# A change to a kernel

A Trainium2 kernel in raw Bass. Each change is traced through the code before it is run; then its result is given, and at the end why.

## The inputs

From the reference program:

~~~python
kernel_name = 'mk_gnn_preln_d4_gnn_r8_1c03f0'
~~~

The reference program's inputs, by name, type and shape:

~~~text
x: float32 [12500, 64]
src: int32 [200000]
dst: int32 [200000]
edge_attr_32: float32 [200000, 32]
edge_type_16: int32 [200000]
L0_gnn_weight: float32 [16, 64, 64]
L0_gnn_h_bias: float32 [64]
L0_gnn_loop_weight: float32 [64, 64]
L1_gnn_W: float32 [64, 128]
L1_gnn_b: float32 [64]
L2_gnn_W1: float32 [160, 128]
L2_gnn_b1: float32 [128]
L2_gnn_W2: float32 [128, 64]
L2_gnn_b2: float32 [64]
L2_gnn_Wn: float32 [64, 64]
L2_gnn_bn: float32 [64]
L3_gnn_u: float32 [256, 64]
L3_gnn_W1: float32 [96, 128]
L3_gnn_b1: float32 [128]
L3_gnn_W2: float32 [192, 64]
L3_gnn_b2: float32 [64]
~~~

## The kernel

This version passes the check below. Parts that the changes do not touch are left out, as marked.

~~~python
from contextlib import ExitStack
import concourse.bass as bass
from concourse import mybir
F32 = mybir.dt.float32
BF16 = mybir.dt.bfloat16
I32 = mybir.dt.int32
ALU = mybir.AluOpType
ACT = mybir.ActivationFunctionType
AX = mybir.AxisListType
DVE_ENGINE = mybir.EngineType.DVE
SP_ENGINE = mybir.EngineType.SP
ACT_ENGINE = mybir.EngineType.Activation
PE_ENGINE = mybir.EngineType.PE
P = 128
D = 64
FE = 32
H = 128
RELS = 16
DEG = D + FE
N = 12500
E = 200000
KW = 7
BLK = P * KW
NB = -(-N // BLK)
# ... lines 25 to 27 left out
TILES = 4
GE = P * TILES
PER = 8
SLOTS = 4
ITERS = -(-E // (GE * PER))
G = ITERS * PER
CH = -(-G // P)
# ... lines 35 to 38 left out
F8 = mybir.dt.float8e4
# ... lines 40 to 58 left out
DENSE_1 = 312
DENSE_EDGES = DENSE_1 * GE
DENSE_CH = -(-DENSE_1 // P)
HI = NPAD // P
PIECES, PIECE = 4, 25
CUTS = 2
HALF_ROWS = 50
UNIT_COLS = 10
WIDEST = 7
STRIP_COLS = 128
HOT_END = HI * WIDEST
HOT_W = HOT_END + (2 * HALF_ROWS - HI) * WIDEST
# ... lines 71 to 73 left out
TABLE_ROWS = DENSE_EDGES // ROW_STEP + SPARE_ROWS
PACKED = (TABLE_ROWS - 1) * ROW_STEP + P
# ... lines 76 to 81 stand in the diff
    for cols, shapes in PANEL_STRIPS:
        panels.append((cols, len(shapes), node, at))
        for shape in shapes:
# ... lines 85 to 98 left out
PANELS, STRIPS, FRAMES, RUNS, DENSE_NODES, COUNT_TILES, TABLE = lay_out()
def make_units():
    units, ends = [], []
    for strip, (_, _, begin, end) in enumerate(STRIPS):
# ... lines 103 to 110 left out
UNITS, STRIP_UNITS = make_units()
TILE_WIDTH = [width for width, tiles, _, _ in FRAMES for _ in range(tiles)]
UNIT_TILES = [held[-1][3] + held[-1][1] for _, held in UNITS]
QUADS = -(-COUNT_TILES // TILES)
LIST_CH = -(-COUNT_TILES // P)
CHECKED = STRIP_UNITS[0]
SEQUENCE = list(range(len(PANELS)))[::-1]
SPANS = ((29, 8), (72, 16), (116, 24), (164, 32), (201, 40), (242, 48), (290, 56), (335, 64), (380, 72), (384, 80),
         (G, P))
# ... lines 120 to 122 left out
def gnn_program(nc, x, src, dst, edge_attr, edge_type, w_rel, b_rel, w_loop, w_sum, b_sum,
# ... lines 124 to 131 left out
    counts = nc.dram_tensor("counts", [TABLE], F8).ap()
    packed = nc.dram_tensor("packed", [PACKED], I32).ap()
    list_table = nc.dram_tensor("list_table", [TABLE_ROWS, P], I32).ap()
    with ExitStack() as ctx:
        def sb(name, shape, dt=F32, scope=ctx):
            return scope.enter_context(nc.sbuf_tensor(name, shape, dt))
        held = []
        def sem(name):
            held.append(nc.alloc_semaphore(name=name))
            return held[-1]
# ... lines 142 to 146 left out
        acc = sb("acc", [P, ACC_W])
        rel_dst = sb("rel_dst", [P, (G + PER) * TILES])
        idx_src = sb("idx_src", [P, (G + PER) * TILES], I32)
# ... lines 150 to 153 left out
        control = [{n: sb(f"{n}{t}", [1, w], I32) for n, w in (("last", 1), ("last_block", 1), ("outs", 1), ("runs", 1),
                                                              ("first", 1), ("first_block", 1),
                                                              ("schedule", NB + 1))} for t in range(2)]
# ... lines 157 to 163 left out
        ident = sb("ident", [P, P])
# ... lines 165 to 174 left out
        layer0 = ExitStack()
        idx_rel = sb("idx_rel", [P, (G + PER) * TILES], I32, layer0)
        low_key = sb("low_key", [P, LIST_CH * P], BF16, layer0)
        frame_key = sb("frame_key", [P, LIST_CH * P], F32, layer0)
        count_iota = sb("count_iota", [P, HI * WIDEST], F16, layer0)
# ... lines 180 to 187 stand in the diff
            end_phase()
            first_nodes(nc, sem, xs, w0_parts, rel_table, ident, locals())
            end_phase()
        env = locals()
# ... lines 192 to 195 left out
        for layer in range(4):
# ... lines 197 to 201 left out
def setup(nc, sem, env):
    x, src, dst, edge_type = env["x"], env["src"], env["dst"], env["edge_type"]
    xs, ident, iota, ident_bf = env["xs"], env["ident"], env["iota"], env["ident_bf"]
# ... lines 205 to 207 left out
    w_edge, acc, base_row, passes = env["w_edge"], env["acc"], env["base_row"], env["passes"]
# ... lines 209 to 218 left out
    lists_ready = sem("setup_lists_ready")
# ... lines 220 to 229 left out
    with ExitStack() as scope:
        def sb(name, shape, dt=F32):
            return scope.enter_context(nc.sbuf_tensor(name, shape, dt))
# ... lines 233 to 243 stand in the diff
        all_in = sb("all_in", [P, 1])
        low_end, high_end = ACC_W - DENSE_CH * GE - 3 * LIST_CH * P, ACC_W - DENSE_CH * GE
        packed_i = acc[:, high_end:ACC_W].bitcast(I32).rearrange("p (c e) -> p c e", c=DENSE_CH)
# ... lines 247 to 250 left out
        group_of = sb("group_of", [P, CH])
        span = sb("span", [P, CH])
        lowest = sb("lowest", [P, CH])
# ... lines 254 to 263 left out
        row_ps = scope.enter_context(nc.psum_tensor("row_ps", [P, 512], F32))
# ... lines 265 to 272 left out
        idx_src, idx_rel, rel_dst = env["idx_src"], env["idx_rel"], env["rel_dst"]
        count_iota, control, ordered, masked = (env["count_iota"], env["control"], env["ordered"],
                                                env["masked"])
        list_cols = env["list_cols"]
        packed, list_table = env["packed"], env["list_table"]
# ... lines 278 to 285 stand in the diff
                nc.gpsimd.memset(raw_dst[:, CH - 1, :], int(PAD_DST)).then_inc(zeroed, 1)
                nc.gpsimd.memset(raw_src[:, CH - 1, :], 0).then_inc(zeroed, 1)
                nc.gpsimd.memset(raw_typ[:, CH - 1, :], 0).then_inc(zeroed, 1)
# ... lines 289 to 298 left out
                nc.gpsimd.iota(iteration[:, :].rearrange("b (i g) -> b i g", g=PER), [[1, ITERS], [0, PER]],
                               base=1, channel_multiplier=0,
# ... lines 301 to 385 left out
            def _(dve):
                done = [0]
                def link(ins):
                    done[0] += 1
                    ins.then_inc(chain, 1)
                    dve.wait_ge(chain, done[0])
# ... lines 392 to 423 left out
                link(nc.vector.tensor_copy(first_wide[:, :, :],
                                           first[:, 0:DENSE_CH].unsqueeze(2).to_broadcast([P, DENSE_CH, P])))
                dve.sem_inc(firsts_ready, 1)
# ... lines 427 to 433 stand in the diff
                link(nc.vector.tensor_tensor(inside[:, :, :], off_f[:, :, :], spread(span), ALU.is_lt))
                link(nc.vector.scalar_tensor_tensor(out=inside[:, :, :], in0=off_f[:, :, :], scalar=0.0,
# ... lines 436 to 441 stand in the diff
                link(nc.vector.tensor_scalar(all_in[:, :], sum_ps[:, 0:1], float(E), None, ALU.is_equal))
                link(nc.vector.scalar_tensor_tensor(out=fast[:, :], in0=sum_ps[:, 1:2], scalar=0.0,
                                                    in1=all_in[:, :], op0=ALU.is_equal, op1=ALU.mult))
# ... lines 445 to 449 left out
                link(nc.vector.tensor_scalar(base_f[:, :], first[:, :], fast[:, 0:1], None, ALU.mult))
                link(nc.vector.tensor_copy(base_wide[:, :, :],
# ... lines 452 to 457 stand in the diff
                                                    in1=w0_parts[:, 0, :], op0=ALU.mult, op1=ALU.subtract))
                link(nc.vector.tensor_copy(w0_parts[:, 1, :], w0[:, :]))
                nc.vector.tensor_tensor(w0_parts[:, 2, :], w0[:, :], w0_parts[:, 1, :], ALU.subtract)
# ... lines 461 to 465 left out
                link(nc.vector.tensor_copy(first_row[:, :], search_ps[:, 0:DENSE_1]))
                dve.wait_ge(turned, len(lists) + 1)
# ... lines 468 to 473 stand in the diff
                nc.vector.tensor_reduce(ready[:, :], iteration[:, :], AX.X, ALU.max).then_inc(ready_made, 1)
                dve.wait_ge(turned, len(lists) + 3)
# ... lines 476 to 480 left out
                dve.wait_ge(turned, len(lists) + 4)
# ... lines 482 to 485 left out
            def _(pe):
# ... lines 487 to 496 left out
                for n, (to, laid, c) in enumerate(lists):
                    if n >= 4:
                        pe.wait_ge(evacuated, n - 3)
                    if c == 0:
# ... lines 501 to 512 stand in the diff
                    last.then_inc(turned, 1)
                turn_rows()
                for c in range(CH):
# ... lines 516 to 519 left out
                for half in range(2):
                    nc.tensor.transpose(w_ps[0:D, half * D:(half + 1) * D],
                                        w_sum_raw[:, half * D:(half + 1) * D],
                                        ident[0:D, 0:D]).then_inc(turned, 1)
# ... lines 524 to 527 left out
            def _(act):
                act.wait_ge(edges_loaded, 9 * 16)
# ... lines 530 to 540 stand in the diff
                            bias=float(-P) if to is rel_dst else 0.0)
                    nc.scalar.copy(
                        to[:, c * GE:c * GE + groups * TILES].rearrange("p (g u) -> p u g", u=TILES),
                        turned_lists[:, :, 0:groups]).then_inc(evacuated, 1)
# ... lines 545 to 548 left out
    link(nc.vector.tensor_copy(control["last"][:, :], last_f[0:1, :]))
# ... lines 550 to 553 left out
    link(nc.vector.tensor_scalar(control["first"][:, :], ordered[0:1, :], float(ITERS - 1), None, ALU.mult))
# ... lines 555 to 557 left out
def first_nodes(nc, sem, xs, w0_parts, table, ident, env):
    step = sem("first_step")
# ... lines 560 to 564 left out
    high_ready = sem("first_high_ready")
# ... lines 566 to 572 left out
    groups_found = sem("first_groups_found")
    places_found = sem("first_places_found")
    acc, dst, list_table = env["acc"], env["dst"], env["list_table"]
    list_cols, list_group, frame_key = env["list_cols"], env["list_group"], env["frame_key"]
    first_row = env["first_row"]
    table_stored, lists_in = env["table_stored"], env["lists_in"]
# ... lines 579 to 587 stand in the diff
        def sb(n, shape, dt=F32):
            return scope.enter_context(nc.sbuf_tensor("first_" + n, shape, dt))
        def ps(n, shape):
            return scope.enter_context(nc.psum_tensor("first_" + n, shape, F32))
        mean = sb("mean", [P, KW])
        rstd = sb("rstd", [P, KW])
        xc = sb("xc", [P, KW, D])
# ... lines 595 to 597 left out
        rows = [sb(f"rows{k}", [P, RELS * D]) for k in range(KW)]
        group_i = sb("group_i", [P, LIST_CH], I32)
        below = acc[:, 0:LIST_CH * DENSE_1].rearrange("p (c g) -> p c g", c=LIST_CH)
        place_f = sb("place_f", [P, LIST_CH])
        place_i = sb("place_i", [P, LIST_CH], I32)
        group_rows = acc[:, 0:LIST_CH * GE].bitcast(I32).rearrange("p (c e) -> p c e", c=LIST_CH)
# ... lines 604 to 606 left out
        row_ps = [ps(f"row_ps{i}", [P, 1024]) for i in range(2)]
        with nc.Block() as block:
# ... lines 609 to 647 left out
            def _(act):
# ... lines 649 to 657 left out
                def copy_rows(b, s, more):
                    for k in range(KW):
# ... lines 660 to 666 left out
                        nc.scalar.copy(rows[k][:, :], row_ps[slot][:, :]).then_inc(rows_copied, 1)
# ... lines 668 to 672 left out
                copy_rows(NB - 2, 0, True)
                copy_rows(NB - 1, 1, False)
# ... lines 675 to 704 stand in the diff
                dve.sem_inc(low_ready, 1)
                def linker(at):
                    done = [0]
                    def link(ins):
                        done[0] += 1
                        ins.then_inc(step, 1)
                        dve.wait_ge(step, at + done[0])
                    return link
                def normalise(b, s, at):
                    xb = xs[:, bass.ds(b, 1), :].rearrange("p a (k f) -> p (a k) f", k=KW)
# ... lines 715 to 786 left out
            def _(sp):
                to = table.rearrange("(b k p r) f -> b k p (r f)", p=P, k=KW, r=RELS)
                for k in range(KW):
                    sp.sem_inc(stored[k], 16)
                with sp.Fori(0, NB) as b:
                    for k in range(KW):
                        sp.wait_ge(rows_copied, b * KW + k + 3)
                        sp.dma_start(to[bass.ds(b, 1), k].rearrange("a p f -> (a p) f"),
                                     rows[k][:, :]).then_inc(stored[k], 16)
                for k in range(KW):
                    sp.wait_ge(stored[k], 16 * NB + 16)
# ... lines 798 to 804 stand in the diff
def layer_phase(nc, sem, layer, env):
    name = f"layer{layer}_"
    mlp = layer == 2
    final = layer == 3
    dense = layer in (1, 3)
    build = layer == 0
    nxt = layer + 1
    paired = nxt in (1, 3)
    acc = env["acc"]
# ... lines 814 to 818 left out
    ident, ident_bf, iota = env["ident"], env["ident_bf"], env["iota"]
    xs, rel_dst, edge_attr, out = env["xs"], env["rel_dst"], env["edge_attr"], env["out"]
    counts, keep = env["counts"], env["keep"]
    list_cols, lists_in = env["list_cols"], env["lists_in"]
    low_key, frame_key, count_iota = env["low_key"], env["frame_key"], env["count_iota"]
    control = env["control"][0 if layer == 0 else 1]
# ... lines 825 to 831 stand in the diff
    PARTS = 11
    PART_STEPS = (((0,), (), (1, 2, 3, 4), (), (5, 6), (7, 8), (9, 10)) if dense else
# ... lines 834 to 836 left out
    first_step = {}
    for b in range(NB - 1):
        if not dense:
            first_step[b] = BLOCK_ENDS[b] - FIRST * PER
        else:
            ready = 0
            for k, n in enumerate(SEQUENCE):
                cols, held, node, _ = PANELS[n]
# ... lines 845 to 865 left out
    acc_added = sem(name + "acc_added")
    cleared = sem(name + "cleared")
    shifted = sem(name + "shifted")
    if layer in (0, 2):
# ... lines 870 to 879 left out
    if build:
        ones_ready = sem(name + "ones_ready")
# ... lines 882 to 888 left out
        evacuated = sem(name + "evacuated")
        counts_stored = [sem(name + f"counts_stored{j}") for j in range(2)]
# ... lines 891 to 896 stand in the diff
        piece_done = sem(name + "piece_done")
        low_copied = sem(name + "low_copied")
# ... lines 899 to 927 left out
    with ExitStack() as scope:
        def sb(n, shape, dt=F32):
            return scope.enter_context(nc.sbuf_tensor(name + n, shape, dt))
        def ps(n, shape=(P, 512), dt=F32):
            return scope.enter_context(nc.psum_tensor(name + n, list(shape), dt))
        if mlp:
# ... lines 934 to 940 stand in the diff
            sum_ps = [ps(f"sum_ps{i}") for i in range(2)]
            window_iota = ps("window_iota")[:, 0:P]
# ... lines 943 to 950 left out
        else:
            sum_ps = [ps(f"sum_ps{i}") for i in range(2)]
            window_iota = ps("window_iota")[:, 0:P]
        stage_rows = {0: D, 1: DEG + 1, 2: H, 3: DEG + 1}[layer]
        stage = sb("stage", [P, BLK])
        mean = sb("mean", [P, KW])
        rstd = sb("rstd", [P, KW])
        if not final:
            xc = sb("xc", [P, KW, D])
# ... lines 960 to 964 left out
        rows = sb("rows", [P, KW, D + 2 * H]) if nxt == 2 else None
        zero_rows = sb("zero_rows", [P, H]) if nxt == 2 else None
        post_ps = ps("post_ps")
        own_ps = post_ps
        ht_ps = ps("ht_ps") if mlp else post_ps
        row_ps = [ps(f"row_ps{i}")[:, 0:D + 2 * H] for i in range(2)] if nxt == 2 else None
        out_w = D + 1 if nxt == 2 else D
        stores = 1 if final else 2
        steps = {0: 9, 1: 12, 2: 10, 3: 1}[layer]
        halves = [range(0, 4), range(4, KW)]
        out_blocks = out[0:(NB - 1) * BLK, :].rearrange("(b k p) f -> b p k f", p=P, k=KW)
# ... lines 976 to 983 stand in the diff
            cover = sb("cover", [P, -(-LIST_CH // TILES)])
            ones = sb("ones", [P, P])
            last_f = sb("last_f", [P, 1])
            unit_ps = [ps(f"unit_ps{i}", (P, 1024)) for i in range(2)]
            cert_ps, cover_ps = unit_ps[0][:, 0:1], unit_ps[0][:, 1:2]
# ... lines 989 to 996 stand in the diff
            units_before, u, spent = [0], 0, 0
            for q in range(NG):
                share_by = min(max(q + 1 - BEGIN, 0), END - BEGIN)
# ... lines 1000 to 1011 left out
        if dense:
            RING = 3
# ... lines 1014 to 1060 left out
        with nc.Block() as block:
# ... lines 1062 to 1091 left out
            def _(sp):
# ... lines 1093 to 1147 left out
                def load_piece(s):
# ... lines 1149 to 1151 left out
                    of = counts[at:at + held * P * HI * cols].rearrange("(s p w) -> p s w", s=held, p=P)
# ... lines 1153 to 1156 left out
                def load_pairs(s):
                    of = slice(-(-s * PIECE // KW), min(-(-(s + 1) * PIECE // KW), NB))
# ... lines 1159 to 1163 left out
                        if s < RING:
                            load_piece(s)
# ... lines 1166 to 1175 stand in the diff
                            load_attr(NIT, first, q + SLOTS - NG, None)
                        for k in stored_at.get(q, []):
# ... lines 1178 to 1219 left out
                sp.sem_inc(branch_begun, 1)
            @block.scalar
            def _(act):
                if mlp:
                    act.sem_inc(flip_ready, 1)
                act.sem_inc(stored, 16 * stores)
                if layer == 0:
                    act.sem_inc(attr_ready, SLOTS)
# ... lines 1228 to 1233 stand in the diff
                    act.sem_inc(rows_copied, 2)
                def place_attr(n, g):
                    j = g % SLOTS
                    act.wait_ge(attr_in[g], n * 16 + 16)
# ... lines 1238 to 1243 stand in the diff
                    nc.scalar.copy(attr_t[g % 2][:, :], attr_ps)
                    nc.scalar.copy(sel_t[g % 2][:, :], sel_ps).then_inc(flip_ready, 1)
# ... lines 1246 to 1248 left out
                def relu(n, g):
                    act.wait_ge(pre_added, n * PER + g + DONE)
                    nc.scalar.activation(msg[g][:, :, :], msg[g][:, :, :], ACT.Relu).then_inc(relu_ready, 1)
                def take_keys(m):
                    of = CHUNKS[m]
                    at = slice(of[0] * P, (of[-1] + 1) * P)
                    act.wait_ge(keys_turned, 2 * m + 1)
                    nc.scalar.activation(low_key[:, at], unit_ps[m % 2][:, 0:len(of) * P], ACT.Copy,
                                         bias=-1.0).then_inc(keys_out, 1)
# ... lines 1258 to 1358 left out
                if build:
                    place_attr(0, 0)
# ... lines 1361 to 1366 stand in the diff
                            evacuate(u)
                        if q in parts_at:
# ... lines 1369 to 1406 left out
            def _(dve):
                nc.vector.tensor_scalar(window_iota, iota[:, :], masked[:, 0:1], None, ALU.add).then_inc(shifted, 1)
                if layer == 0:
                    nc.vector.memset(stage[D:D + 1, :], 1.0)
                if nxt == 2:
                    nc.vector.memset(ht[D:DEG + 1, :], 0.0).then_inc(ht_zeroed, 1)
                    dve.wait_ge(ht_zeroed, 1)
                if not final:
                    nc.vector.memset(ht[D:D + 1, :], 1.0)
# ... lines 1416 to 1426 stand in the diff
                                          post_ps[:, 0:DEG + 1]).then_inc(fold_copied, 1)
                    dve.wait_ge(folded, 1)
                    nc.vector.tensor_copy(wp3a[:, 0:D], post_ps[0:DEG + 1, 128:128 + D]).then_inc(fold_ready, 1)
                    dve.wait_ge(fold_ready, 1)
                nc.vector.memset(acc[0:sums, :], 0.0).then_inc(cleared, 1)
                dve.sem_inc(acc_added, 2)
# ... lines 1433 to 1459 left out
                def edges(n, p, i):
# ... lines 1461 to 1469 left out
                    else:
                        select(n, i, 0)
                        bases = load_bases(DVE_ENGINE, p, i * PER)
                        for t in range(PER):
                            if t + 1 < PER:
# ... lines 1475 to 1480 stand in the diff
                    at = slice(of[0], of[-1] + 1)
                    if m == 0:
                        dve.wait_ge(lists_in, 16 * LIST_CH)
                    if m >= 2:
                        dve.wait_ge(keys_turned, 2 * (m - 1))
                    def link(ins):
                        unpacks[0] += 1
                        ins.then_inc(unpack_step, 1)
                        dve.wait_ge(unpack_step, unpacks[0])
                    raw = frame_key[:, of[0] * P:(of[-1] + 1) * P].bitcast(I32).rearrange("p (c e) -> p c e", c=n)
                    hi, lo, node = [room_of(m, t, I32)[:, 0:n, :] for t in range(3)]
                    rel, inside, key = [room_of(m, t, F32)[:, 0:n, :] for t in range(3, 6)]
# ... lines 1493 to 1574 left out
                    def link(ins):
                        done[0] += 1
                        ins.then_inc(step, 1)
                        dve.wait_ge(step, m * steps + done[0])
# ... lines 1579 to 1664 left out
                if mlp:
                    for q in range(3):
                        select_group(q)
                    for q in range(LAST_STEP):
# ... lines 1669 to 1678 left out
                        if q in parts_at:
                            if parts_at[q][0][0] == 0:
                                dve.wait_ge(acc_added, min(q, NG) + 2)
                            node_parts(*parts_at[q])
                if build:
                    unpacks, checks, certs = [0], [0], [0]
                    select_group(0)
                    for q in range(NG):
                        if q % PER == 0:
# ... lines 1688 to 1693 stand in the diff
                        check_to(units_before[q + 1])
                        if q in parts_at:
                            if parts_at[q][0][0] == 0:
                                dve.wait_ge(acc_added, q + 2)
# ... lines 1698 to 1736 left out
                if mlp:
                    first = nc.s_assert_within(load_first(dve), min_val=0, max_val=ITERS - 1,
                                               skip_runtime_bounds_check_because="the table holds iterations")
                    for g in range(3):
                        select(NIT, first, g)
                run(dve, DVE_ENGINE, edges, nodes, next_window)
            @block.tensor
# ... lines 1744 to 1750 stand in the diff
                    nc.tensor.matmul(post_ps[0:DEG + 1, 128:128 + D], sq[:, :, :].rearrange(
                        "p k f -> p (k f)")[:, 0:DEG + 1], wp3b[:, :], start=True, stop=True).then_inc(folded, 1)
                    pe.wait_ge(fold_ready, 1)
                if mlp:
                    pe.sem_inc(flipped, SLOTS)
                    pe.sem_inc(pre_ready, SLOTS)
# ... lines 1757 to 1776 left out
                def sum_up(n, g, span=P):
# ... lines 1778 to 1786 left out
                    rows = 2 * D if dense else sums
# ... lines 1788 to 1791 left out
                def edges(n, p, i):
                    for t in range(PER):
                        if mlp:
# ... lines 1795 to 1800 stand in the diff
                    if m >= 2:
                        pe.wait_ge(keys_out, 2 * (m - 1))
# ... lines 1803 to 1807 left out
                def count_unit(u):
                    _, held = UNITS[u]
# ... lines 1810 to 1905 left out
                    hidden(NIT, 0)
                if build:
# ... lines 1908 to 1913 stand in the diff
                                count_unit(u)
                        if q in parts_at:
# ... lines 1916 to 1933 left out
def kernel(**inputs):
# ... lines 1935 to 1940 left out
    for name in _INS:
        a = _np.ascontiguousarray(inputs[name])
        arrays[f"in_{name}_dram"] = a
        args.append(nc.dram_tensor(f"in_{name}_dram", a.shape, _mybir.dt.from_np(a.dtype),
# ... lines 1945 to 1949 left out
~~~

## The check

Each version is built for the chip and then run in the instruction-level simulator with its race detector on. The run must end, and the outputs must be finite and agree with the reference within bounds. A version can fail by a data race, a semaphore race, a deadlock, NaN or inf, wrong values, a read of memory that it has not written, or a refusal by the build. The simulator fills memory that was never written with NaN and refuses most reads of bytes that still belong to an earlier tile.

## Change 1, to the kernel above

~~~diff
--- before.py
+++ after.py
@@ -76,6 +76,7 @@
 NO_NODE = 1 << 16
 BLOCK_ENDS = (107, 151, 184, 212, 237, 259, 279, 298, 316, 333, 349, 364, 379)
 COUNT_MAX = 15.5
+EARLY, EARLY_NODES = 24, 64
 HIGH = 4096.0
 def lay_out():
     panels, strips, frames, runs, node, tile, at = [], [], [], [], 0, 0, 0
@@ -180,8 +181,13 @@
         list_cols = sb("list_cols", [P, 3, LIST_CH], F32, layer0)
         list_group = sb("list_group", [P, LIST_CH], F32, layer0)
         first_row = sb("first_row", [P, DENSE_1], F32, layer0)
+        early_room = sb("early_room", [P, HALF_ROWS * STRIP_COLS], F32, layer0)
+        early_x = early_room[:, 0:EARLY * TILES * D].rearrange("p (g u f) -> p g u f", g=EARLY, u=TILES)
+        rel_key = sb("rel_key", [P, EARLY * TILES], F32, layer0)
+        early_row = sb("early_row", [1, EARLY], I32, layer0)
         table_stored = nc.alloc_semaphore(name="table_stored")
         lists_in = nc.alloc_semaphore(name="lists_in")
+        early_in = nc.alloc_semaphore(name="early_in")
         with ExitStack() as early:
             w0_parts = sb("w0_parts", [P, 3, D + RELS * D], BF16, early)
             setup(nc, sem, locals())
@@ -233,11 +239,13 @@
         raw_dst = sb("raw_dst", [P, CH, GE], I32)
         raw_src = sb("raw_src", [P, CH, GE], I32)
         raw_typ = sb("raw_typ", [P, CH, GE], I32)
-        dst_f = sb("dst_f", [P, CH, GE])
-        src_f = sb("src_f", [P, CH, GE])
+        dst_f, src_f, inside = [env["early_room"][:, t * CH * GE:(t + 1) * CH * GE].rearrange("p (c e) -> p c e", c=CH)
+                                for t in range(3)]
         row_f = sb("row_f", [P, CH, GE])
         off_f = sb("off_f", [P, CH, GE])
-        inside = sb("inside", [P, CH, GE])
+        key_f = sb("key_f", [P, 1, GE])
+        typ_f = sb("typ_f", [P, 1, GE])
+        late = sb("late", [P, 1])
         first = sb("first", [P, CH])
         base_f = sb("base_f", [P, CH])
         in_span = sb("in_span", [P, 2])
@@ -278,8 +286,9 @@
         table_stored, first_row = env["table_stored"], env["first_row"]
         passes_f, ordered_row, spare = env["passes_f"], env["ordered_row"], env["spare"]
         fast = ordered[0]
+        rel_key, early_row = env["rel_key"], env["early_row"]
         lists = ([(idx_src, src_f, c) for c in range(CH)] + [(idx_rel, row_f, c) for c in range(CH)]
-                 + [(rel_dst, off_f, c) for c in range(CH)])
+                 + [(rel_dst, off_f, c) for c in range(CH)] + [(rel_key, key_f, 0)])
         with nc.Block() as block:
             @block.gpsimd
             def _(pool):
@@ -427,7 +436,7 @@
                 def spread(t):
                     return t[:, :].unsqueeze(2).to_broadcast([P, CH, GE])
                 link(nc.vector.tensor_tensor(off_f[:, :, :], dst_f[:, :, :], spread(first), ALU.subtract))
-                dve.wait_ge(lists_ready, 2)
+                dve.wait_ge(lists_ready, 3)
                 nc.vector.scalar_tensor_tensor(out=row_f[:, :, :], in0=src_f[:, :, :], scalar=float(RELS),
                                                in1=row_f[:, :, :], op0=ALU.mult,
                                                op1=ALU.add).then_inc(lists_ready, 1)
@@ -436,6 +445,11 @@
                                                     in1=inside[:, :, :], op0=ALU.is_ge, op1=ALU.mult))
                 link(nc.vector.tensor_reduce(in_span[:, 0:1], inside[:, :, :], AX.XY, ALU.add))
                 link(nc.vector.tensor_tensor(lowest[:, :], first[:, :], lowest[:, :], ALU.is_lt))
+                link(nc.vector.tensor_scalar(late[:, :], group_of[:, 0:1], float(EARLY), None, ALU.is_lt))
+                link(nc.vector.scalar_tensor_tensor(out=late[:, :], in0=first[:, 0:1],
+                                                    scalar=float(EARLY_NODES - P // RELS), in1=late[:, :],
+                                                    op0=ALU.is_gt, op1=ALU.mult))
+                link(nc.vector.tensor_tensor(lowest[:, 0:1], lowest[:, 0:1], late[:, :], ALU.max))
                 link(nc.vector.tensor_reduce(in_span[:, 1:2], lowest[:, :], AX.X, ALU.max))
                 dve.sem_inc(span_ready, 1)
                 dve.wait_ge(span_summed, 1)
@@ -452,6 +466,10 @@
                                            base_f[:, :].unsqueeze(2).to_broadcast([P, CH, NB])))
                 nc.vector.tensor_tensor(off_f[:, :, :], dst_f[:, :, :], spread(base_f),
                                         ALU.subtract).then_inc(lists_ready, 1)
+                dve.wait_ge(lists_ready, 5)
+                nc.vector.scalar_tensor_tensor(out=key_f[:, :, :], in0=off_f[:, 0:1, :], scalar=float(RELS),
+                                               in1=typ_f[:, :, :], op0=ALU.mult,
+                                               op1=ALU.add).then_inc(lists_ready, 1)
                 dve.wait_ge(loaded, 16 * LOADS)
                 link(nc.vector.tensor_scalar(w0_parts[:, 0, :], w0[:, :], 1.0 / HIGH, None, ALU.mult))
                 link(nc.vector.scalar_tensor_tensor(out=w0[:, :], in0=w0[:, :], scalar=1.0 / HIGH,
@@ -468,6 +486,8 @@
                 link(nc.vector.tensor_copy(base_row[:, :], row_ps[0:1, 0:CH * P]))
                 nc.vector.tensor_scalar(ordered_row[:, :], row_ps[0:1, 0:CH * P], spare[0:1, 0:1], None, ALU.add)
                 nc.vector.memset(base_row[:, G:G + PER], P)
+                nc.vector.tensor_scalar(early_row[:, :], row_ps[0:1, 0:EARLY], float(RELS),
+                                        float((EARLY_NODES - P // RELS) * RELS), ALU.mult, ALU.min)
                 link(nc.vector.scalar_tensor_tensor(out=iteration[:, :], in0=row_ps[0:NB, 0:G],
                                                     scalar=block_end[0:NB, 0:1], in1=iteration[:, :],
                                                     op0=ALU.is_lt, op1=ALU.mult))
@@ -501,12 +521,14 @@
                         if to is idx_src:
                             pe.wait_ge(lists_ready, 1)
                         if to is idx_rel:
-                            pe.wait_ge(lists_ready, 3)
+                            pe.wait_ge(lists_ready, 4)
+                        if to is rel_key:
+                            pe.wait_ge(lists_ready, 6)
                         if to is rel_dst:
                             pe.wait_ge(span_ready, 1)
                             nc.tensor.matmul(sum_ps[:, 0:2], ones[:, :], in_span[:, :], start=True,
                                              stop=True).then_inc(span_summed, 1)
-                            pe.wait_ge(lists_ready, 4)
+                            pe.wait_ge(lists_ready, 5)
                     view = laid[:, c, :].rearrange("g (p u) -> g u p", u=TILES)
                     for u in range(TILES):
                         last = nc.tensor.transpose(turn_ps[n % 4][:, u * P:(u + 1) * P], view[:, u, :], ident[:, :])
@@ -530,11 +552,12 @@
                 nc.scalar.copy(dst_f[:, :, :], raw_dst[:, :, :]).then_inc(dst_ready, 1)
                 nc.scalar.copy(src_f[:, :, :], raw_src[:, :, :]).then_inc(lists_ready, 1)
                 nc.scalar.copy(row_f[:, :, :], raw_typ[:, :, :]).then_inc(lists_ready, 1)
+                nc.scalar.copy(typ_f[:, :, :], raw_typ[:, 0:1, :]).then_inc(lists_ready, 1)
                 for n, (to, _, c) in enumerate(lists):
                     act.wait_ge(turned, n + 1)
                     turned_lists = turn_ps[n % 4][:, :].rearrange("p (u g) -> p u g", u=TILES)
-                    groups = min(P, G - c * P)
-                    if c == 0:
+                    groups = EARLY if to is rel_key else min(P, G - c * P)
+                    if c == 0 and to is not rel_key:
                         nc.scalar.activation(
                             to[:, G * TILES:(G + PER) * TILES].rearrange("p (g u) -> p u g", u=TILES),
                             turned_lists[:, :, 0:PER], ACT.Copy,
@@ -579,9 +602,7 @@
     SEARCH = 4
     SEARCHES = [range(c, min(c + SEARCH, LIST_CH)) for c in range(0, LIST_CH, SEARCH)]
     groups_in = [sem(f"first_groups_in{i}") for i in range(len(SEARCHES))]
-    GROUPS_FROM, GROUPS_EACH = 2, 3
-    FOUND_IN = 6 + len(SEARCHES)
-    FETCHED = 6
+    AHEAD = 28
     STEPS = 9
     NORM_STEPS = 8
     with ExitStack() as scope:
@@ -675,30 +696,27 @@
             @block.gpsimd
             def _(pool):
                 lists = frame_key[:, :].bitcast(I32).rearrange("p (c e) -> p c e", c=LIST_CH)
-                fetched = 0
-                for b in range(NB):
-                    pool.wait_ge(high_ready, b + 1)
-                    if b == GROUPS_FROM:
-                        pool.wait_ge(groups_found, 1)
-                    if b >= GROUPS_FROM:
-                        of = dst[0:E // GE * GE].rearrange("(g e) -> g e", e=GE)
-                        begun = (b - GROUPS_FROM) * GROUPS_EACH
-                        for c in range(begun, min(begun + GROUPS_EACH, LIST_CH)):
-                            nc.gpsimd.indirect_dma_start(
-                                group_rows[:, c, :], None, of,
-                                bass.IndirectOffsetOnAxis(ap=group_i[:, c:c + 1], axis=0)
-                            ).then_inc(groups_in[c // SEARCH], 16)
-                    if b < FOUND_IN:
-                        continue
-                    if b == FOUND_IN:
-                        pool.wait_ge(places_found, 1)
-                        pool.wait_ge(table_stored, 16)
-                    for c in range(fetched, min(fetched + FETCHED, LIST_CH)):
+                x, idx_src, early_x = env["x"], env["idx_src"], env["early_x"]
+                def gather_x(tiles):
+                    for t in tiles:
                         nc.gpsimd.indirect_dma_start(
-                            lists[:, c, :], None, list_table,
-                            bass.IndirectOffsetOnAxis(ap=place_i[:, c:c + 1], axis=0)).then_inc(lists_in, 16)
-                    fetched = min(fetched + FETCHED, LIST_CH)
-                assert fetched == LIST_CH
+                            early_x[:, t // TILES, t % TILES, :], None, x,
+                            bass.IndirectOffsetOnAxis(ap=idx_src[:, t:t + 1], axis=0)).then_inc(env["early_in"], 16)
+                gather_x(range(AHEAD))
+                pool.wait_ge(groups_found, 1)
+                of = dst[0:E // GE * GE].rearrange("(g e) -> g e", e=GE)
+                for c in range(LIST_CH):
+                    nc.gpsimd.indirect_dma_start(
+                        group_rows[:, c, :], None, of,
+                        bass.IndirectOffsetOnAxis(ap=group_i[:, c:c + 1], axis=0)
+                    ).then_inc(groups_in[c // SEARCH], 16)
+                gather_x(range(AHEAD, EARLY * TILES))
+                pool.wait_ge(places_found, 1)
+                pool.wait_ge(table_stored, 16)
+                for c in range(LIST_CH):
+                    nc.gpsimd.indirect_dma_start(
+                        lists[:, c, :], None, list_table,
+                        bass.IndirectOffsetOnAxis(ap=place_i[:, c:c + 1], axis=0)).then_inc(lists_in, 16)
             @block.vector
             def _(dve):
                 dve.sem_inc(own_added, 1)
@@ -798,7 +816,8 @@
 def norm_steps(nc, link, xb, mean, var, xc, sq):
     link(nc.vector.tensor_reduce(mean, xb, AX.X, ALU.add))
     link(nc.vector.tensor_scalar(mean, mean, 1.0 / D, None, ALU.mult))
-    link(nc.vector.tensor_tensor(xc[:, :, :], xb, mean.unsqueeze(2).to_broadcast([P, KW, D]), ALU.subtract))
+    link(nc.vector.tensor_tensor(xc[:, :, :], xb, mean.unsqueeze(2).to_broadcast(list(xb.shape)),
+                                 ALU.subtract))
     link(nc.vector.tensor_tensor(sq[:, :, :], xc[:, :, :], xc[:, :, :], ALU.mult))
     link(nc.vector.tensor_reduce(var, sq[:, :, :], AX.X, ALU.add))
     link(nc.vector.tensor_scalar(var, var, 1.0 / D, EPS, ALU.mult, ALU.add))
@@ -825,7 +844,7 @@
     ordered, masked = (env["ordered"][0 if layer == 0 else 1], env["masked"][0 if layer == 0 else 1])
     width = H if mlp else D
     sums = D + FE + 1 if layer == 0 else width
-    FIRST = DENSE_1 // PER if dense else 0
+    FIRST = DENSE_1 // PER if dense else EARLY // PER if build else 0
     NIT = ITERS - 1 - FIRST
     NG = NIT * PER
     STEPS = PIECES * CUTS * len(PANELS) if dense else NG
@@ -891,6 +910,17 @@
         certified = sem(name + "certified")
         cert_summed = sem(name + "cert_summed")
         control_step = sem(name + "control_step")
+        early_w_in = sem(name + "early_w_in")
+        early_attr_in = [sem(name + f"early_attr_in{j}") for j in range(2)]
+        early_placed = sem(name + "early_placed")
+        early_step = sem(name + "early_step")
+        early_var = sem(name + "early_var")
+        early_std = sem(name + "early_std")
+        early_ready = sem(name + "early_ready")
+        early_summed = sem(name + "early_summed")
+        early_added = sem(name + "early_added")
+        early_out = sem(name + "early_out")
+        early_final = sem(name + "early_final")
     if dense:
         pair_in = [sem(name + f"pair_in{s}") for s in range(PIECES)]
         piece_in = [sem(name + f"piece_in{j}") for j in range(3)]
@@ -934,7 +964,7 @@
             acc = sb("hidden_acc", [P, ACC_W])
         idx_slot = [sb(f"idx{g}", [P, TILES], I32) for g in range(PER)]
         msg = [sb(f"msg{g}", [P, TILES, 2 * D], F16) if dense else
-               sb(f"msg{g}", [P, TILES, P if layer == 0 else width]) for g in range(PER)]
+               sb(f"msg{g}", [P, TILES, width if layer else DEG + 1]) for g in range(PER)]
         sel = [sb(f"sel{j}", [P, TILES, P], F16 if dense else F32) for j in range(SLOTS)]
         attr = [sb(f"attr{j}", [P, TILES * FE]) for j in range(SLOTS)] if layer in (0, 2) else None
         if mlp:
@@ -976,8 +1006,13 @@
         if build:
             HOT, STAGES = 3, 2
             low_hot = [sb(f"low_hot{j}", [P, TILES, P], BF16) for j in range(HOT)]
-            frame_hot = [sb(f"frame_hot{j}", [P, TILES, HOT_W], BF16) for j in range(HOT)]
-            strip = [sb(f"strip{j}", [P, 2 * HALF_ROWS * STRIP_COLS], F8) for j in range(STAGES)]
+            hot_words = TILES * HOT_W // 2
+            hot_room = sb("hot_room", [P, HOT * hot_words])
+            frame_hot = [hot_room[:, j * hot_words:(j + 1) * hot_words].bitcast(BF16).rearrange(
+                "p (u c) -> p u c", u=TILES) for j in range(HOT)]
+            strip_bytes = 2 * HALF_ROWS * STRIP_COLS
+            strip = [env["early_room"][:, j * strip_bytes // 4:(j + 1) * strip_bytes // 4].bitcast(F8)
+                     for j in range(STAGES)]
             cert = sb("cert", [P, STRIP_COLS])
             direct = sb("direct", [P, 2 * CHECKED])
             found = sb("found", [P, 2])
@@ -989,8 +1024,30 @@
             def room_of(m, t, dt):
                 return strip[m % 2][:, t * 2048:(t + 1) * 2048].bitcast(dt).rearrange("p (c e) -> p c e", c=TILES)
             CHUNKS = [range(c, min(c + TILES, LIST_CH)) for c in range(0, LIST_CH, TILES)]
-            CHUNK_EVERY, BEGIN, END = 2, 12, NG - 4
-            chunk_at = {1 + CHUNK_EVERY * m: m for m in range(len(CHUNKS))}
+            CHUNK_EVERY, BEGIN, END = 2, EARLY + 14, NG - 4
+            CHUNK_FROM = EARLY + 3
+            early_x, rel_key, early_row = env["early_x"], env["rel_key"], env["early_row"]
+            ends = [0, RELS * EARLY_NODES, RELS * (EARLY_NODES + D)]
+            for words in 2 * [TILES * (DEG + 1)] + 2 * [TILES * P] + 2 * [TILES * FE]:
+                ends.append(ends[-1] + words)
+            assert ends[-1] <= HOT * hot_words
+            in_hot = [hot_room[:, a:b] for a, b in zip(ends, ends[1:])]
+            by_rel = in_hot[0][0:DEG + 1, :].rearrange("p (n r) -> p n r", r=RELS)
+            early_w = in_hot[1][0:D, :]
+            early_msg = [at.rearrange("p (u f) -> p u f", u=TILES) for at in in_hot[2:4]]
+            early_sel = [at.rearrange("p (u n) -> p u n", u=TILES) for at in in_hot[4:6]]
+            early_attr = in_hot[6:8]
+            early_mean = sb("early_mean", [P, TILES])
+            early_rstd = sb("early_rstd", [P, TILES])
+            early_xc = sb("early_xc", [P, TILES, D])
+            early_sq = sb("early_sq", [P, TILES, D])
+            early_rest = sb("early_rest", [P, EARLY_NODES])
+            early_ps = [post_ps[0:DEG + 1, j * P:(j + 1) * P] for j in range(2)]
+            early_out_ps = post_ps[0:D, 2 * P:2 * P + EARLY_NODES]
+            EARLY_STEPS = 7
+            assert EARLY % PER == 0 and P // RELS == SPANS[0][1] and EARLY <= SPANS[0][0]
+            assert EARLY + 4 < min(first_step.values())
+            chunk_at = {CHUNK_FROM + CHUNK_EVERY * m: m for m in range(len(CHUNKS))}
             assert max(chunk_at) < BEGIN
             weight = [sum(tiles * (3 * width + 11) for width, tiles, _, _ in held) +
                       6 * sum(width for width, _, _, _ in held) + 12 for _, held in UNITS]
@@ -1166,10 +1223,20 @@
                 first = sp.snap(load_first(sp))
                 for g in range(PER):
                     load_idx(first, g)
+                def load_early(e):
+                    if e >= 2:
+                        sp.wait_ge(early_placed, e - 1)
+                    sp.dma_start(early_attr[e % 2][:, :], groups[e]).then_inc(early_attr_in[e % 2], 16)
                 if build:
+                    sp.dma_start(early_w[:, :].rearrange("i (r o) -> i r o", r=RELS),
+                                 env["w_rel"].rearrange("r i o -> i r o")).then_inc(early_w_in, 16)
+                    load_early(0)
+                    load_early(1)
                     for q in range(SLOTS):
                         load_attr_group(q)
                     for q in range(NG):
+                        if q + 2 < EARLY:
+                            load_early(q + 2)
                         if q + SLOTS < NG:
                             load_attr_group(q + SLOTS)
                         else:
@@ -1228,6 +1295,9 @@
                     for g in range(PER):
                         nc.scalar.activation(msg[g][:, :, D + FE:D + FE + 1],
                                              ident[:, 0:TILES].unsqueeze(2), ACT.Copy, bias=1.0, scale=0.0)
+                    for j in range(2):
+                        nc.scalar.activation(early_msg[j][:, :, D + FE:D + FE + 1],
+                                             ident[:, 0:TILES].unsqueeze(2), ACT.Copy, bias=1.0, scale=0.0)
                 if not final:
                     act.sem_inc(ht_ready, 1)
                 if nxt == 2:
@@ -1238,6 +1308,15 @@
                     act.wait_ge(summed, n * PER + g + SLOT_PER)
                     nc.scalar.copy(msg[g][:, :, D:D + FE],
                                    attr[j][:, :].rearrange("p (u f) -> p u f", u=TILES)).then_inc(attr_ready, 1)
+                def place_early(e):
+                    act.wait_ge(early_attr_in[e % 2], 16 * (e // 2) + 16)
+                    if e >= 2:
+                        act.wait_ge(early_summed, e - 1)
+                    nc.scalar.copy(early_msg[e % 2][:, :, D:D + FE],
+                                   early_attr[e % 2][:, :].rearrange("p (u f) -> p u f", u=TILES)
+                                   ).then_inc(early_placed, 1)
+                    act.wait_ge(early_var, e + 1)
+                    nc.scalar.activation(early_rstd[:, :], early_rstd[:, :], ACT.Sqrt).then_inc(early_std, 1)
                 def copy_flipped(n, g):
                     act.wait_ge(flipped, n * PER + g + 1 + SLOTS)
                     act.wait_ge(pre_ready, n * PER + g + 3)
@@ -1361,6 +1440,8 @@
                     for q in range(NG):
                         if q + 1 < NG:
                             place_attr((q + 1) // PER, (q + 1) % PER)
+                        if q < EARLY:
+                            place_early(q)
                         if q in chunk_at:
                             take_keys(chunk_at[q])
                         for u in range(units_before[q], units_before[q + 1]):
@@ -1416,11 +1497,10 @@
                 if nxt == 2:
                     nc.vector.memset(zero_rows[:, :], 0.0).then_inc(zero_ready, 1)
                 if build:
-                    for j in range(HOT):
-                        nc.vector.memset(frame_hot[j][:, :, HOT_END:HOT_W], 1.0).then_inc(ones_ready, 1)
                     nc.vector.memset(cert[:, :], 0.0).then_inc(ones_ready, 1)
                     nc.vector.memset(ones[:, :], 1.0).then_inc(ones_ready, 1)
-                    dve.wait_ge(ones_ready, HOT + 2)
+                    nc.vector.memset(by_rel[:, :, :], 0.0).then_inc(ones_ready, 1)
+                    dve.wait_ge(ones_ready, 3)
                 if build:
                     dve.wait_ge(fold_turned, 1)
                     nc.vector.tensor_copy(sq[:, :, :].rearrange("p k f -> p (k f)")[:, 0:DEG + 1],
@@ -1475,6 +1555,54 @@
                                 select(n, i, t + 1)
                             add_sums(n, t, bases[t])
                     dve.wait_ge(acc_added, (n + 1) * PER + 2)
+                def make_early(e):
+                    done = [e * EARLY_STEPS]
+                    def link(ins):
+                        done[0] += 1
+                        ins.then_inc(early_step, 1)
+                        dve.wait_ge(early_step, done[0])
+                    if e == 0:
+                        dve.wait_ge(env["early_in"], 16 * EARLY * TILES)
+                    norm_steps(nc, link, early_x[:, e, :, :], early_mean[:, :], early_rstd[:, :], early_xc, early_sq)
+                    dve.sem_inc(early_var, 1)
+                    if e >= 2:
+                        dve.wait_ge(early_summed, e - 1)
+                    nc.vector.tensor_tensor(
+                        early_sel[e % 2][:, :, :],
+                        rel_key[:, e * TILES:(e + 1) * TILES].unsqueeze(2).to_broadcast([P, TILES, P]),
+                        window_iota.unsqueeze(1).to_broadcast([P, TILES, P]), ALU.is_equal).then_inc(early_ready, 1)
+                    dve.wait_ge(early_std, e + 1)
+                    link(nc.vector.reciprocal(early_rstd[:, :], early_rstd[:, :]))
+                    nc.vector.scalar_tensor_tensor(
+                        out=early_msg[e % 2][:, :, 0:D], in0=early_xc[:, :, :], scalar=0.0,
+                        in1=early_rstd[:, :].unsqueeze(2).to_broadcast([P, TILES, D]), op0=ALU.max,
+                        op1=ALU.mult).then_inc(early_ready, 1)
+                def load_early_bases(e):
+                    _, values = nc.values_load_multi_w_load_instructions(
+                        early_row[0:1, e:e + PER], engines=[DVE_ENGINE], min_val=0,
+                        max_val=(EARLY_NODES - P // RELS) * RELS,
+                        skip_runtime_bounds_check_because="the row is bounded where it is made")
+                    return values
+                def add_early(e, base):
+                    dve.wait_ge(early_summed, e + 1)
+                    if e:
+                        dve.wait_ge(early_added, e)
+                    to = by_rel[:, :, :].rearrange("p n r -> p (n r)")[:, bass.ds(base, P)]
+                    nc.vector.tensor_tensor(to, to, early_ps[e % 2], ALU.add).then_inc(early_added, 1)
+                def finish_early(groups_added):
+                    dve.wait_ge(early_added, EARLY)
+                    nc.vector.tensor_reduce(early_rest[D:DEG + 1, :], by_rel[D:DEG + 1, :, :], AX.X,
+                                            ALU.add).then_inc(early_final, 1)
+                    dve.wait_ge(early_final, 1)
+                    dve.wait_ge(acc_added, groups_added + 2)
+                    dve.wait_ge(early_out, 1)
+                    for rows, more in ((slice(D, DEG + 1), early_rest[D:DEG + 1, :]), (slice(0, D), early_out_ps)):
+                        to = acc[rows, 0:EARLY_NODES]
+                        nc.vector.tensor_tensor(to, to, more, ALU.add).then_inc(early_final, 1)
+                    dve.wait_ge(early_final, 3)
+                    for j in range(HOT):
+                        nc.vector.memset(frame_hot[j][:, :, HOT_END:HOT_W], 1.0).then_inc(ones_ready, 1)
+                    dve.wait_ge(ones_ready, HOT + 3)
                 def unpack(m):
                     of = CHUNKS[m]
                     n = len(of)
@@ -1688,6 +1816,16 @@
                             bases = load_ordered(DVE_ENGINE, FIRST * PER + q)
                         if q + 1 < NG:
                             select_group(q + 1)
+                        if q < EARLY:
+                            if q % PER == 0:
+                                next_early = load_early_bases(q)
+                            make_early(q)
+                        if 0 < q <= EARLY:
+                            add_early(q - 1, early_bases[(q - 1) % PER])
+                        if q < EARLY and q % PER == 0:
+                            early_bases = next_early
+                        if q == EARLY + 2:
+                            finish_early(q)
                         if q in chunk_at:
                             unpack(chunk_at[q])
                         hots_to(quads_before[q], quads_before[q + 1])
@@ -1744,7 +1882,7 @@
             def _(pe):
                 pe.sem_inc(summed, PER)
                 if build:
-                    pe.wait_ge(ones_ready, HOT + 2)
+                    pe.wait_ge(ones_ready, 3)
                     nc.tensor.transpose(post_ps[:, 0:DEG + 1], wp3a[:, :], ident[0:DEG + 1, 0:DEG + 1]
                                         ).then_inc(fold_turned, 1)
                     pe.wait_ge(fold_copied, 1)
@@ -1795,6 +1933,22 @@
                             flip(n + (t + 2) // PER, (t + 2) % PER)
                             hidden(n + (t + 1) // PER, (t + 1) % PER)
                         sum_up(n, t)
+                def sum_early(e):
+                    pe.wait_ge(early_ready, 2 * e + 2)
+                    pe.wait_ge(early_placed, e + 1)
+                    if e >= 2:
+                        pe.wait_ge(early_added, e - 1)
+                    for u in range(TILES):
+                        last = nc.tensor.matmul(early_ps[e % 2], early_msg[e % 2][:, u, :], early_sel[e % 2][:, u, :],
+                                                start=u == 0, stop=u == TILES - 1)
+                    last.then_inc(early_summed, 1)
+                def weigh_early():
+                    pe.wait_ge(early_added, EARLY)
+                    pe.wait_ge(early_w_in, 16)
+                    for r in range(RELS):
+                        last = nc.tensor.matmul(early_out_ps, early_w[:, r * D:(r + 1) * D], by_rel[0:D, :, r],
+                                                start=r == 0, stop=r == RELS - 1)
+                    last.then_inc(early_out, 1)
                 def turn_keys(m):
                     of = CHUNKS[m]
                     pe.wait_ge(unpacked, m + 1)
@@ -1908,6 +2062,10 @@
                     for q in range(LAST_STEP):
                         if q < NG:
                             sum_up(q // PER, q % PER, span_of(FIRST * PER + q))
+                            if q < EARLY:
+                                sum_early(q)
+                            if q == EARLY + 1:
+                                weigh_early()
                             if q in chunk_at:
                                 turn_keys(chunk_at[q])
                             for u in range(units_before[q], units_before[q + 1]):
~~~

### Trace

1. Hunks in order.
   - Constants EARLY=24 and EARLY_NODES=64.
   - New SBUF: `early_room`, `rel_key`, `early_row`. New semaphore: `early_in`.
   - Setup: `dst_f`, `src_f` and `inside` move into `early_room`; `key_f`, `typ_f` and `late` are added; the `lists_ready` thresholds shift; a 13th list is added; `early_row` is made.
   - first_nodes: the Pool loop is rewritten and gathers x.
   - `norm_steps`: the broadcast shape is taken from `xb`.
   - Layer 0: FIRST=3 and eleven early semaphores; `msg` narrows to 97; `hot_room` holds `frame_hot` and the early buffers; `strip` aliases `early_room`; `early_ps` and `early_out_ps` sit in `post_ps`; SP, ACT, DVE and PE gain early steps.

2. Sizes. ITERS=49, G=392, CH=4.
   - The three aliases take 3·2048=6144 words of 6400. `early_x` takes 24·4·64=6144. The two strips take 2·12800 bytes=6400 words. All fit.
   - HI=98, HOT_W=700, so `hot_room` is 4200 words. The early ends are 1024, 2048, 2824, 3848 and 4104, so the assertion holds.

3. Is `lists_ready` counted correctly? ACT posts src, row and typ, which makes 3. DVE waits for 3 and posts `row_f` (4), then `off_f` (5); it waits for 5 and posts `key_f` (6). PE waits 1, 4, 5 and 6 for its four lists. `span_ready` precedes the 5, and PE's matmul gives `span_summed` before PE waits for it. There is no cycle, and every threshold names one producer.

4. Is the 13th list evacuated correctly? With c=0, `if to is rel_key` is reached inside `if c == 0`. The guard `c == 0 and to is not rel_key` skips the tail write at column 1568, which `rel_key` lacks. The copy writes 24·4=96 columns, the whole tensor. The turned thresholds use `len(lists)`, so they follow.

5. Does the node range hold? The `late` term clears the fast flag if any first node in groups 0–23 exceeds 56. `early_row` is clamped to 56·16=896, and 896+128=1024 is the end of `by_rel`. A node offset below 8 gives a key below 128. The indices stay in bounds.

6. Pool in first_nodes. The `high_ready` waits go. Do the gathers still have their indices? `gather_x` reads `idx_src` from the earlier phase. `group_rows` still follows `groups_found`; the list gathers still follow `places_found` and `table_stored`. DVE waits `early_in` for 16·96 before its first read. The dropped waits carried no visible data dependency for these operands.

7. Reuse of the rooms.
   - `unpack` first writes the strip room at q=27. The last `early_x` reads are at q=23, inside linked steps that DVE waits for. Closed.
   - `frame_hot` ones are written at q=26, after `early_final` reaches 3. That follows `early_out`, so PE has finished `early_w` and `by_rel`. `early_msg` and `early_sel` are finished because `early_added` is 24. Where hots begin is left out.

8. The ready counts. `ones_ready` gets cert, ones and `by_rel`, which is 3; three later memsets make 6=HOT+3. `norm_steps` shows six links and the reciprocal is the seventh, matching EARLY_STEPS.
   SP's slot e%2 is refilled only after `early_placed` reaches e-1, so place(e-2) has read it. `finish_early(26)` waits `acc_added` 28, which is 2 plus groups 0–25.

9. Do the early engines wait in a cycle? At e=0 DVE normalises and raises `early_var`; ACT places the attributes and returns `early_std`; DVE posts ready 1 and 2; PE sums. At e=23 PE wants `early_added` 22, which is add 21, done at q=22. At q=24 DVE adds group 23, and at q=25 PE weighs with `early_added` 24. There is no cycle.

10. Operand legality. `early_sel` compares SBUF `rel_key` with PSUM `window_iota`, one PSUM input. `add_early` and the final adds also take one. The 33-row operands start at partition 64. The matmuls contract 128 and 64 partitions and write at most 128 columns. Nothing here is refused on the visible lines.

11. PSUM placement. The layer's PSUM is `sum_ps` 2 banks, `window_iota` 1, `post_ps` 1 and `unit_ps` 4, which is 8 in all. `post_ps` is [128,512] F32, 2 KiB, so one bank. `early_ps[0]` is columns 0–127 and `early_ps[1]` columns 128–255, both on partitions 0–96. The two halves therefore share one bank in all four quadrants.

12. Does anything keep DVE's read of one half apart from PE's write of the other? Take e=1.
   - DVE runs `make_early(1)`, whose last instruction raises `early_ready` to 4. It then goes to `add_early(0, …)`, waits `early_summed` 1, and reads `early_ps[0]`.
   - PE in `sum_early(1)` waits `early_ready` 4 and `early_placed` 2. The `early_added` wait is skipped for e<2. It writes `early_ps[1]`.
   - Both are released by the same point, and neither waits for the other.

13. A middle trip, e=10. PE needs `early_added` 9, meaning add(8). DVE's add(9) waits `early_summed` 10, which is sum(9). Once `early_ready` is 22, PE writes half 0 while DVE reads half 1 in the same bank. At e=23 PE requires only `early_added` 22, so add(22) may overlap sum(23). The waits protect each half from reuse, not the shared bank.

14. Could the surrounding work order them? PE's `sum_up(q)` comes before `sum_early(q)` and may delay it, but it imposes no completion of `add_early(q-1)`. The Trainium skill's page on PSUM says two engines must be separated by bank and quadrant, that disjoint columns still collide, and that hardware neither arbitrates nor stalls. Four fp32 matmuls beside one DVE add starting from the same event is the natural overlap.

15. Other `post_ps` users. The initial fold is ordered by `fold_copied` and `fold_ready` before the early steps. Node work begins no earlier than 107-24=83. `weigh_early` waits for all 24 adds, and DVE reads its output after `early_out`. These close.

16. Remaining uncertainty lies in unseen index helpers with FIRST=3 and in register use. Printed lines such as `span_of(FIRST * PER + q)` carry the offset. The leading forecast is the PSUM bank conflict between `sum_early(e)` and `add_early(e-1)`. Its memory halves are distinct, so a checker comparing only bytes would not see it.

Verdict before the run: it fails with a data race (chance of passing: 40 in 100).

### Result

The version failed with a data race.

~~~text
PsumBankConflict: PSUM bank conflict (core 0): PE WRITE(layer0_post_ps) and the earlier DVE READ(layer0_post_ps) both use PSUM bank 3, partitions 0-31, and nothing orders them: the earlier instruction is DVE instruction #271 and engine PE is only synchronized with DVE instructions through #270.
Prior Instruction I-12002 : DVE TensorTensor out=[dt.float32@layer0_hot_room_set:R[DVE_tmp_12005][[4200, 97], [1, 128]]] in=[dt.float32@layer0_hot_room_set:R[DVE_tmp_12005][[4200, 97], [1, 128]], dt.float32@layer0_post_ps_set:[[512, 97], [1, 128]]] op=AluOpType.add  update:S[layer0_early_added]++1
Current Instruction I-21206 :  PE Matmult wait:S[layer0_early_placed]>=2 out=[dt.float32@layer0_post_ps_set+128:[[512, 97], [1, 128]]] in=[dt.float32@layer0_hot_room_set+3336:[[4200, 128], [1, 128]], dt.float32@layer0_hot_room_set+2436:[[4200, 128], [1, 97]]] start_tensor_calc=True stop_tensor_calc=False tile_size=(128, 128) tile_position=(0, 0) 
~~~

## Trying a fix

Step 12 found it. The PE Matmult waiting for `early_placed` 2 writes `layer0_post_ps` at +128, so it is `sum_early(1)`; DVE #271 is `add_early(0)`, and PE knows DVE only through #270. `sum_early` must wait for `add_early(e - 1)`, not `add_early(e - 2)`.

~~~diff
--- before.py
+++ after.py
@@ -1937,6 +1937,6 @@
                     pe.wait_ge(early_ready, 2 * e + 2)
                     pe.wait_ge(early_placed, e + 1)
-                    if e >= 2:
-                        pe.wait_ge(early_added, e - 1)
+                    if e:
+                        pe.wait_ge(early_added, e)
                     for u in range(TILES):
                         last = nc.tensor.matmul(early_ps[e % 2], early_msg[e % 2][:, u, :], early_sel[e % 2][:, u, :],
~~~

`add_early(e - 1)` already waits for `sum_early(e - 1)`; now `sum_early(e)` waits for that add, so the two alternate on the bank. No cycle appears: the add follows `make_early(e)` on DVE and needs only `early_summed` e, while `sum_up(q)` precedes `sum_early(q)` on PE. `weigh_early` already waits for all 24 adds. The remaining risk is a fault that the first one hid in later steps or left-out lines. Chance of passing: 77 in 100.

The patched version passed the check.

The run confirms that ordering `sum_early(e)` after `add_early(e - 1)` ends the conflict; the patched version was not run on a chip. The order cures the fault but gives up the overlap of one group's matmuls with the previous add. "must wait" is too strong: halves in different banks would also do. "needs only `early_summed` e" is false: past the first group, the line `dve.wait_ge(early_added, e)` adds a wait.

## Why change 1 failed

The deciding rule, from the Trainium skill's PSUM page, is that accesses by two engines need an order per bank and quadrant, not per address. Before the change there was no `early_ps`, and the fold waits ordered the users of `post_ps` that the printed lines show ahead of the group loop. That page measures TensorE writes against VectorE reads as a hardware error in which the colliding read mostly returns wrong data, so an overlap on a chip would put the sums at risk (not run).

The trace in hindsight. Step 12 decided it, on step 11's bank sum; steps 13 and 14 hold too. Step 10 is false in one place: "the final adds also take one" PSUM input; the 33-row add reads `early_rest` and `acc`, both SBUF, so it takes none. Step 1 miscounts: the eleven early names are twelve semaphores, since `early_attr_in` is a list of two. The verdict is unaffected. Step 6's dropped `high_ready` waits and step 7's start of the hots rested partly on left-out lines; the patched version leaves both as the change made them and passes, which settles them for the simulator only. Step 16's doubt about unseen index helpers is settled the same way.

To carry over. When a change double-buffers a PSUM tensor by slicing columns, compute the bank of each slice and check that waits order any two accesses by different engines (TensorE, VectorE, ScalarE), reads included, to the same bank and quadrant, not just reuse of the same half.
